# A change to a kernel

A Trainium2 kernel in raw Bass for eight cores. Each change is traced through the code before it is run; then its result is given, and at the end why.

## The inputs

From the reference program:

~~~python
kernel_name = 'mk_seq_preln_d1_jaxref_1024_888129'
def setup_inputs(seed: int = 0):
    np.random.seed(seed)
    _w = jnp.asarray
    def _L0_attn_setup():
        import jax, jax.numpy as jnp
        import numpy as np
        B, N, DIM = (2, 4096, 1024)
        H, DH, F = (16, 64, 256)
        key = jax.random.key(seed)
        ks = jax.random.split(key, 12)
        s = 1.0 / np.sqrt(DIM)
        inp = {'x': jax.random.normal(ks[0], (B, N, DIM), jnp.float32), 'Wq': jax.random.normal(ks[1], (DIM, H * DH), jnp.float32) * s, 'bq': jax.random.normal(ks[2], (H * DH,), jnp.float32) * 0.02, 'Wk': jax.random.normal(ks[3], (DIM, H * DH), jnp.float32) * s, 'bk': jax.random.normal(ks[4], (H * DH,), jnp.float32) * 0.02, 'Wv': jax.random.normal(ks[5], (DIM, H * DH), jnp.float32) * s, 'bv': jax.random.normal(ks[6], (H * DH,), jnp.float32) * 0.02, 'Wproj': jax.random.normal(ks[7], (H * DH, DIM), jnp.float32) * s, 'bproj': jax.random.normal(ks[8], (DIM,), jnp.float32) * 0.02, 'wq_feat': jax.random.normal(ks[9], (DH, F), jnp.float32) / np.sqrt(DH), 'wk_feat': jax.random.normal(ks[10], (DH, F), jnp.float32) / np.sqrt(DH)}
        return inp
    _L0_attn_in = _L0_attn_setup()
    def _L0_ffn_setup():
        import jax, jax.numpy as jnp
        import numpy as np
        D_MODEL = 1024
        D_FF = 4096
        NUM_EXPERTS = 8
        B, N = (16, 1024)
        key = jax.random.key(seed)
        ks = jax.random.split(key, 7)
        s_in = 1.0 / np.sqrt(D_MODEL)
        s_ff = 1.0 / np.sqrt(D_FF)
        return {'x': jax.random.normal(ks[0], (B, N, D_MODEL), dtype=jnp.float32), 'Wr': jax.random.uniform(ks[1], (D_MODEL, NUM_EXPERTS), jnp.float32, -s_in, s_in), 'br': jax.random.uniform(ks[2], (NUM_EXPERTS,), jnp.float32, -s_in, s_in), 'W1': jax.random.uniform(ks[3], (NUM_EXPERTS, D_MODEL, D_FF), jnp.float32, -s_in, s_in), 'b1': jax.random.uniform(ks[4], (NUM_EXPERTS, D_FF), jnp.float32, -s_in, s_in), 'W2': jax.random.uniform(ks[5], (NUM_EXPERTS, D_FF, D_MODEL), jnp.float32, -s_ff, s_ff), 'b2': jax.random.uniform(ks[6], (NUM_EXPERTS, D_MODEL), jnp.float32, -s_ff, s_ff)}
    _L0_ffn_in = _L0_ffn_setup()
    _d = {
        "L0_attn_x": _L0_attn_in["x"],
        "L0_attn_Wq": _L0_attn_in["Wq"],
        "L0_attn_bq": _L0_attn_in["bq"],
        "L0_attn_Wk": _L0_attn_in["Wk"],
        "L0_attn_bk": _L0_attn_in["bk"],
        "L0_attn_Wv": _L0_attn_in["Wv"],
        "L0_attn_bv": _L0_attn_in["bv"],
        "L0_attn_Wproj": _L0_attn_in["Wproj"],
        "L0_attn_bproj": _L0_attn_in["bproj"],
        "L0_attn_wq_feat": _L0_attn_in["wq_feat"],
        "L0_attn_wk_feat": _L0_attn_in["wk_feat"],
        "L0_ffn_Wr": _L0_ffn_in["Wr"],
        "L0_ffn_br": _L0_ffn_in["br"],
        "L0_ffn_W1": _L0_ffn_in["W1"],
        "L0_ffn_b1": _L0_ffn_in["b1"],
        "L0_ffn_W2": _L0_ffn_in["W2"],
        "L0_ffn_b2": _L0_ffn_in["b2"],
    }
    _x0 = _d["L0_attn_x"]
    _d["L0_attn_x"] = jax.random.normal(jax.random.fold_in(jax.random.key(seed), 1), (8, 8192, 1024), dtype=_x0.dtype)
    del _x0
    return _d
~~~

## The kernel

This version passes the check below. Parts that the changes do not touch are left out, as marked.

~~~python
import contextlib
import numpy as np
import ml_dtypes
import concourse.bass as bass
import concourse.mybir as mybir
from concourse.bass_utils import run_bass_kernel_spmd
F32 = mybir.dt.float32
BF16 = mybir.dt.bfloat16
I32 = mybir.dt.int32
AF = mybir.ActivationFunctionType
ALU = mybir.AluOpType
AXX = mybir.AxisListType.X
N_CORES = 8
SEQ = 8192
D = 1024
H = 16
FD = 256
DFF = 4096
NEXP = 8
TG = 512
NG = SEQ // TG
NSUB = SEQ // 128
NU = 8 * NG
TC = 256
NCT = SEQ // TC
LAG_Q = 7
LAG_N = 10
LAG_P = 18
RING = 11
NSLOT = NU + LAG_P + 4
KB = 1024
SMALL0 = 16512
MAIN0 = 20352
MAIN_END = MAIN0 + 204 * KB
# ... lines 35 to 41 left out
def build_program():
    nc = bass.Bass("TRN2", target_bir_lowering=False)
    x_d = nc.dram_tensor("x", [SEQ, D], F32, kind="ExternalInput")
    wq_d = nc.dram_tensor("wq", [D, D], F32, kind="ExternalInput")
    wk_d = nc.dram_tensor("wk", [D, D], F32, kind="ExternalInput")
    wv_d = nc.dram_tensor("wv", [D, D], F32, kind="ExternalInput")
    wp_d = nc.dram_tensor("wp", [D, D], F32, kind="ExternalInput")
    bc_d = nc.dram_tensor("bcols", [128, 16], F32, kind="ExternalInput")
    bvr_d = nc.dram_tensor("bvrep", [128, D], F32, kind="ExternalInput")
    bpr_d = nc.dram_tensor("bprep", [128, D], F32, kind="ExternalInput")
    wqf_d = nc.dram_tensor("wqf", [128, FD], F32, kind="ExternalInput")
    wkf_d = nc.dram_tensor("wkf", [128, FD], F32, kind="ExternalInput")
    wr_d = nc.dram_tensor("wr", [128, 512], F32, kind="ExternalInput")
    rc_d = nc.dram_tensor("rconst", [128, 24], F32, kind="ExternalInput")
    w1_d = nc.dram_tensor("w1", [NEXP * D, DFF], F32, kind="ExternalInput")
    b1_d = nc.dram_tensor("b1", [NEXP * 128, 32], F32, kind="ExternalInput")
    w2_d = nc.dram_tensor("w2", [NEXP * DFF, D], F32, kind="ExternalInput")
    b2_d = nc.dram_tensor("b2", [NEXP, D], F32, kind="ExternalInput")
    eye_d = nc.dram_tensor("eyebf", [128, 128], BF16, kind="ExternalInput")
    eyef_d = nc.dram_tensor("eyef", [128, 128], F32, kind="ExternalInput")
    out_d = nc.dram_tensor("out", [SEQ, D], F32, kind="ExternalOutput")
    x1_scr = nc.dram_tensor("x1scr", [SEQ, D], F32, kind="Internal")
    xn_scr = nc.dram_tensor("xnscr", [NG, 128, 8, TG], BF16, kind="Internal")
    y_scr = nc.dram_tensor("yscr", [SEQ, D], BF16, kind="Internal")
    ds_scr = nc.dram_tensor("dsscr", [NG, H, TG], F32, kind="Internal")
    di_scr = nc.dram_tensor("discr", [NG, H, TG], F32, kind="Internal")
    ctx = contextlib.ExitStack()
    def at(name, shape, dt, off):
        return nc.alloc_sbuf_tensor_at(name, shape, dt, offset=off)
    small_at = [SMALL0]
    def small(name, shape, dt):
        n = 4 * int(np.prod(shape[1:]))
        t = at(name, shape, dt, small_at[0])
        small_at[0] += (n + 31) // 32 * 32
        assert small_at[0] <= MAIN0
        return t
    def main(name, shape, dt, kb):
        return at(name, shape, dt, MAIN0 + int(kb * KB))
    def sem(name):
        return ctx.enter_context(nc.semaphore(name))
# ... lines 82 to 103 left out
    mvy = small("mvy", [128, 8], F32)
    lnvy = small("lnvy", [128, 4], F32)
    rstdy = small("rstdy", [128, 4], F32)
    wk = main("wk_s", [128, 8, D], BF16, 0)
    wv = main("wv_s", [128, 8, D], BF16, 16)
    wq = main("wq_s", [128, 8, D], BF16, 32)
    wp = main("wp_s", [128, 8, D], BF16, 48)
# ... lines 111 to 118 left out
    dinvb = main("dinvb", [128, 8, TG], F32, 0)
    attT = [main(f"attT{i}", [128, 8, TG], BF16, 16 + 8 * i) for i in range(2)]
    qT = main("qT", [128, 8, TG], BF16, 80)
    xb = [main(f"xb{i}", [128, D], F32, 88 + 4 * i) for i in range(8)]
    wr = main("wr_s", [128, 512], F32, 120)
    qp = [main(f"qp{i}", [128, 2048], BF16, 128.25 + 4 * i) for i in range(RING)]
# ... lines 125 to 127 left out
    wqf = main("wqf_s", [128, FD], BF16, b0 + 0.25)
    wkf = main("wkf_s", [128, FD], BF16, b0 + 0.75)
    ctxT = main("ctxT", [128, 32, 64], BF16, b0 + 1.25)
    ks = main("ks", [128, 32, 32], BF16, b0 + 5.25)
    bprep = main("bprep_s", [128, D], F32, b0 + 7.25)
    dsb = main("dsb", [128, TG], F32, b0 + 11.25)
    dre = main("dre", [64, 64], F32, b0 + 13.25)
    drr = main("drr", [64, 64], F32, b0 + 13.5)
# ... lines 136 to 143 left out
    PF = [ctx.enter_context(nc.psum_tensor(f"pf{i}", [128, 1024], F32)) for i in range(2)]
    PK = ctx.enter_context(nc.psum_tensor("pk", [128, 512], F32))
    PV = ctx.enter_context(nc.psum_tensor("pv", [128, 512], F32))
    PC = ctx.enter_context(nc.psum_tensor("pc", [128, 512], F32))
    PT = ctx.enter_context(nc.psum_tensor("pt", [128, 512], F32))
    PTb = [b.bitcast(BF16) for b in (PT[:, :], PC[:, :], PF[1][:, 0:512], PF[1][:, 512:1024])]
    PD = PF[1][:, 0:512]
    PR = [PC[:, :], PF[1][:, 512:1024]]
    P1 = [PF[0][:, 0:256], PF[0][:, 512:768], PF[1][:, 0:256], PF[1][:, 512:768]]
    P2 = [PK[:, :], PV[:, :], PC[:, :], PT[:, :]]
    s_eye = sem("s_eye")
# ... lines 155 to 174 left out
    s_kmm = sem("s_kmm")
    s_kev = sem("s_kev")
    s_vmm = sem("s_vmm")
    s_vev = sem("s_vev")
    s_kf = sem("s_kf")
    s_kexp = sem("s_kexp")
# ... lines 181 to 183 left out
    s_cfin = sem("s_cfin")
    s_xnl = [sem(f"s_xnl{i}") for i in range(2)]
    s_qmm = sem("s_qmm")
    s_qev = sem("s_qev")
    s_qf = sem("s_qf")
    s_qexp = sem("s_qexp")
    s_dmm = sem("s_dmm")
    s_dadd = sem("s_dadd")
    s_dst = sem("s_dst")
    s_dld = sem("s_dld")
    s_drc = sem("s_drc")
    s_dist = sem("s_dist")
    s_dbc = [sem(f"s_dbc{i}") for i in range(2)]
    s_n = sem("s_n")
    s_att = sem("s_att")
# ... lines 199 to 201 left out
    s_x1 = sem("s_x1")
    s_x1st = [sem(f"s_x1st{i}") for i in range(8)]
    s_vy = sem("s_vy")
    s_rstdy = sem("s_rstdy")
    s_yaff = sem("s_yaff")
    s_ysm = sem("s_ysm")
    s_wr = sem("s_wr")
    s_yst = [sem(f"s_yst{i}") for i in range(8)]
# ... lines 210 to 214 left out
    s_gw1 = [sem(f"s_gw1_{i}") for i in range(5)]
# ... lines 216 to 221 left out
    s_oc = sem("s_oc")
    s_ost = [sem(f"s_ost{i}") for i in range(3)]
    N_CONST = 3
    def sp_prog(sp):
        def load_xa(n):
            if n >= 8:
                sp.wait_ge(s_aff, n - 7)
            sp.dma_start(out=xa[n % 8][:, :], in_=x_d[n * 128:(n + 1) * 128, :]
                         ).then_inc(s_xa[n % 8], 16)
        def load_xn(g):
            sp.wait_ge(s_xst[g % 2], 16 * (NG // 2))
            if g < 2:
                sp.wait_ge(s_vmm, 8 * (NG - 1 + g))
            else:
                sp.wait_ge(s_qmm, 8 * (g - 1))
            sp.dma_start(out=xnT[g % 2][:, :, :], in_=xn_scr[g]).then_inc(s_xnl[g % 2], 16)
        sp.dma_start(out=eye[:, :], in_=eye_d[:, :]).then_inc(s_eye, 16)
        for n in range(4):
            load_xa(n)
        sp.dma_start(out=bcols[:, :], in_=bc_d[:, :]).then_inc(s_bc, 16)
        sp.wait_ge(s_wk[1], 16)
        sp.dma_start(out=bvrep[:, :], in_=bvr_d[:, :]).then_inc(s_bv, 16)
# ... lines 244 to 248 left out
        sp.dma_start(out=bprep[:, :], in_=bpr_d[:, :]).then_inc(s_const, 16)
        sp.dma_start(out=eyef[:, :], in_=eyef_d[:, :]).then_inc(s_const, 16)
        sp.dma_start(out=rc[:, :], in_=rc_d[:, :]).then_inc(s_const, 16)
# ... lines 252 to 268 left out
        load_xn(0)
        load_xn(1)
        for u in range(NSLOT + 1):
            if u % 4 == 1 and 0 <= (u - 5) // 4 < 2 * NG:
                hf = (u - 5) // 4
                g, r0 = hf // 2, 2 * (hf % 2)
                sp.wait_ge(s_dadd, hf + 1)
                for r in (r0, r0 + 1):
                    sp.dma_start(out=ds_scr[g, 4 * r:4 * r + 4, :], in_=dsb[r:128:32, :]
                                 ).then_inc(s_dst, 16)
                sp.wait_ge(s_dst, 32 * (hf + 1))
                sp.dma_start(out=dre[:, :], in_=ds_scr[g, 4 * r0:4 * r0 + 8, :]
                             .rearrange("h (a b) -> (h a) b", b=64)).then_inc(s_dld, 16)
            if u % 4 == 3 and 0 <= (u - 7) // 4 < 2 * NG:
                hf = (u - 7) // 4
                g, h0 = hf // 2, 8 * (hf % 2)
                sp.wait_ge(s_drc, hf + 1)
                sp.dma_start(out=di_scr[g, h0:h0 + 8, :].rearrange("h (a b) -> (h a) b", b=64),
                             in_=drr[:, :]).then_inc(s_dist, 16)
                sp.wait_ge(s_dist, 16 * (hf + 1))
                if hf == 0:
                    sp.wait_ge(s_kmm, NU)
                if hf >= 2:
                    sp.wait_ge(s_att, 4 * (hf - 1))
                for par in range(2):
                    sp.dma_start(out=dinvb[64 * par:64 * par + 64, h0 // 2:h0 // 2 + 4, :],
                                 in_=di_scr[g, h0 + par:h0 + 8:2, :].partition_broadcast(64)
                                 ).then_inc(s_dbc[hf % 2], 16)
            if u % 8 == 1 and 2 <= (u + 15) // 8 < NG:
                load_xn((u + 15) // 8)
            if u % 2 == 1 and 0 <= (u - 11) // 2 < NSUB:
                n = (u - 11) // 2
                if n < 8:
                    sp.wait_ge(s_cfin, 8)
                else:
                    sp.wait_ge(s_yaff, n - 7)
                    sp.wait_ge(s_x1st[n % 8], 16 * (n // 8))
                sp.dma_start(out=xb[n % 8][:, :], in_=x_d[n * 128:(n + 1) * 128, :]
                             ).then_inc(s_xb[n % 8], 16)
            if u % 2 == 0 and 0 <= (u - LAG_P - 2) // 2 < NSUB:
                n = (u - LAG_P - 2) // 2
                sp.wait_ge(s_x1, 2 * n + 2)
                sp.dma_start(out=x1_scr[n * 128:(n + 1) * 128, :], in_=xb[n % 8][:, :]
                             ).then_inc(s_x1st[n % 8], 16)
            w = u - LAG_P - 6
            if w >= 0 and w % 4 < 2 and w // 4 < NSUB // 2:
                n = 2 * (w // 4) + w % 4
                sp.wait_ge(s_yaff, n + 1)
                sp.dma_start(out=y_scr[n * 128:(n + 1) * 128, :], in_=y[n % 8][:, :]
                             ).then_inc(s_yst[n % 8], 16)
            if u == 3:
                sp.wait_ge(s_cfin, 8)
                sp.dma_start(out=wr[:, :], in_=wr_d[:, :]).then_inc(s_wr, 16)
            if u == NU + 4:
                sp.wait_ge(s_qmm, NU)
                sp.wait_ge(s_qf, 2 * NU)
                for t in range(3):
                    load_yt(sp, t)
                for n in range(3):
                    load_x1(sp, n)
        for t in range(NCT):
            if t + 3 < NCT:
                sp.wait_ge(s_f1, F1_DONE[t])
# ... lines 332 to 341 left out
    def load_yt(sp, t):
        for n in (2 * t, 2 * t + 1):
            sp.wait_ge(s_yst[n % 8], 16 * (n // 8 + 1))
        sp.dma_start_transpose(out=ytc[t % 3][:, :, :], in_=y_scr[t * TC:(t + 1) * TC, :]
                               ).then_inc(s_ytc[t % 3], 16)
    def load_x1(sp, n):
        sp.wait_ge(s_x1st[n % 8], 16 * (n // 8 + 1))
        sp.dma_start(out=x1c[n % 3][:, :], in_=x1_scr[n * 128:(n + 1) * 128, :]
                     ).then_inc(s_x1c[n % 3], 16)
    def act_prog(act):
        n_ln = [0]
        def rstd_of(s_var, n_var, var, ln, out, s_out):
            act.wait_ge(s_var, n_var)
            act.activation(ln, var, AF.Ln, bias=epscol[:, :], scale=1.0).then_inc(s_ln, 1)
            n_ln[0] += 1
            act.wait_ge(s_ln, n_ln[0])
            act.activation(out, ln, AF.Exp, bias=0.0, scale=-0.5).then_inc(s_out, 1)
        def rstd_0(s):
            rstd_of(s_va, s + 1, mv[0][:, 2 * s + 1:2 * s + 2], lnv[0][:, s:s + 1],
                    rstd[0][:, s:s + 1],
                    s_rstd)
        def rstd_a(g):
            rstd_of(s_va, 4 * (g + 1), mv[g % 2][:, 1:8:2], lnv[g % 2][:, 0:4],
                    rstd[g % 2][:, 0:4], s_rstd)
        def rstd_y(j):
            s = 2 * (j % 2)
            rstd_of(s_vy, 2 * (j + 1), mvy[:, 2 * s + 1:2 * s + 4:2], lnvy[:, s:s + 2],
                    rstdy[:, s:s + 2], s_rstdy)
        def t_ev(g, p):
            n, s, half = 8 * g + p, p // 2, p % 2
            act.wait_ge(s_tp, n + 1)
            act.activation(xnT[g][:, 4 * half:4 * half + 4, s * 128:(s + 1) * 128],
                           PTb[n % 4][:, 0:512].rearrange("p (c t) -> p c t", t=128),
                           AF.Copy).then_inc(s_tev, 1)
        def k_ev(g, p):
            act.wait_ge(s_kmm, 8 * g + p + 1)
            act.activation(kT[:, p, :], PK[:, :], AF.Identity, bias=bkc[:, p:p + 1], scale=1.0
                           ).then_inc(s_kev, 1)
        def k_exp(g, p):
            n = 8 * g + p
            for par in range(2):
                act.wait_ge(s_kf, 2 * n + par + 1)
                if par == 0 and n >= 2:
                    act.wait_ge(s_ctx, n - 1)
                act.activation(kp[p % 2][:, par, :], PF[par][:, :], AF.Exp).then_inc(s_kexp, 1)
        def q_ev(n):
            act.wait_ge(s_qmm, n + 1)
            act.activation(qT[:, n % 8, :], PK[:, :], AF.Identity,
                           bias=bqc[:, n % 8:n % 8 + 1], scale=1.0).then_inc(s_qev, 1)
        def q_exp(u, fc):
            act.wait_ge(s_qf, 2 * u + fc + 1)
            if fc == 0 and u >= RING:
                act.wait_ge(s_n, u - RING + 1)
            act.activation(qp[u % RING][:, fc * 1024:(fc + 1) * 1024], PF[0][:, :], AF.Exp
                           ).then_inc(s_qexp, 1)
        act.wait_ge(s_ms, 1)
        act.activation(warm[:, :], epscol[:, :], AF.Ln, bias=epscol[:, :], scale=1.0)
        for s in range(4):
# ... lines 400 to 408 left out
        for g in range(NG):
            for p in range(8):
# ... lines 411 to 415 left out
                elif p >= 1:
                    if p == 1:
                        act.wait_ge(s_const, 16 * N_CONST)
                    q_ev(p - 1)
                if p == 4 and g + 3 < NG:
                    rstd_a(g + 3)
        for u in range(NSLOT + 1):
            if u < NU:
                q_exp(u, 0)
            if u + LAG_Q < NU:
                q_ev(u + LAG_Q)
            if u < NU:
                q_exp(u, 1)
            w = u - LAG_P - 4
            if w >= 0 and w % 4 == 0 and w < NU:
                rstd_y(w // 4)
        act.wait_ge(s_gb1, 16)
        for n, (t, fc) in enumerate(F1_ORDER):
            act.wait_ge(s_f1, n + 1)
            act.activation(hb[t % 3][:, fc, :], P1[n % 4], AF.Relu, bias=b1selT[:, fc:fc + 1],
                           scale=1.0).then_inc(s_hev, 1)
    def dve_prog(dve):
        n_d = [0]
        def mark(ins):
            n_d[0] += 1
            ins.then_inc(s_d, 1)
            return n_d[0]
# ... lines 443 to 464 left out
        def c_acc(g, p):
            dst = ctxacc[:, p * 512:(p + 1) * 512]
            dve.wait_ge(s_ctx, 8 * g + p + 1)
            if g == 0:
                dve.tensor_copy(dst, PC[0:65, :]).then_inc(s_cev, 1)
            else:
                dve.wait_ge(s_cev, 8 * (g - 1) + p + 1)
                dve.tensor_tensor(dst, PC[0:65, :], dst, ALU.add).then_inc(s_cev, 1)
        def v_ev(g, p):
            s, half = p % 4, p // 4
            if g == 0 and p == 0:
                dve.wait_ge(s_bv, 16)
            dve.wait_ge(s_vmm, 8 * g + p + 1)
            dve.tensor_tensor(v[g % 2][:, s, half * 8:half * 8 + 8, 0:64],
                              PV[:, :].rearrange("p (a b) -> p a b", b=64),
                              bvrep[:, half * 512:half * 512 + 512]
                              .rearrange("p (a b) -> p a b", b=64), ALU.add).then_inc(s_vev, 1)
        def c_fin(p):
            pv = PT[:, 0:260].rearrange("p (a b) -> p a b", b=65)
            dve.wait_ge(s_ctf, p + 1)
            dve.tensor_copy(ctxT[:, 4 * p:4 * p + 4, :], pv[:, :, 0:64])
            dve.tensor_copy(ks[:, 4 * p:4 * p + 4, p // 2], pv[:, :, 64]).then_inc(s_cfin, 1)
        def att(n):
            g, p = n // 8, n % 8
            dve.wait_ge(s_n, n + 1)
            if p % 4 == 0:
                dve.wait_ge(s_dbc[p // 4], 32 * (g + 1))
                if p == 0 and g >= 2:
                    dve.wait_ge(s_pr, 8 * (g - 1))
            dve.tensor_tensor(attT[g % 2][:, p, :], PV[:, :], dinvb[:, p, :], ALU.mult
                              ).then_inc(s_att, 1)
        def d_add(hf):
            dve.wait_ge(s_dmm, 2 * hf + 2)
            if hf >= 1:
                dve.wait_ge(s_dst, 32 * hf)
            dve.tensor_scalar(dsb[:, :], PD, 1e-6, None, ALU.add).then_inc(s_dadd, 1)
        def d_rec(hf):
            dve.wait_ge(s_dld, 16 * (hf + 1))
            if hf >= 1:
                dve.wait_ge(s_dist, 16 * hf)
            dve.reciprocal(drr[:, :], dre[:, :]).then_inc(s_drc, 1)
        def x1_ev(w):
            n, half = w // 2, w % 2
            dve.wait_ge(s_pr, w + 1)
            if half == 0:
                dve.wait_ge(s_xbp, n + 1)
            dst = xb[n % 8][:, half * 512:half * 512 + 512]
            dve.tensor_tensor(dst, PR[w % 2], dst, ALU.add).then_inc(s_x1, 1)
        def stats_y(w):
            n, half = w // 2, w % 2
            s = n % 4
            b = 12 * s
            dve.wait_ge(s_x1, w + 1)
            c = mark(dve.bn_stats(bsty[:, b + 6 * half:b + 6 * half + 6],
                                  xb[n % 8][:, half * 512:half * 512 + 512]))
            if half == 1:
                dve.wait_ge(s_d, c)
                dve.bn_aggr(mvy[:, 2 * s:2 * s + 2],
                            bsty[:, b:b + 12].rearrange("p (a b) -> p a b", b=6)
                            ).then_inc(s_vy, 1)
        def apply_y(n):
            s = n % 4
            dve.wait_ge(s_rstdy, n // 2 + 1)
            if n >= 8:
                dve.wait_ge(s_ysm, (n - 8) // 2 + 1)
                dve.wait_ge(s_yst[n % 8], 16 * (n // 8))
            dve.tensor_scalar(y[n % 8][:, :], xb[n % 8][:, :], mvy[:, 2 * s:2 * s + 1],
                              rstdy[:, s:s + 1], ALU.subtract, ALU.mult).then_inc(s_yaff, 1)
        dve.memset(epscol[:, :], 1e-5).then_inc(s_ms, 1)
        for i in range(2):
            dve.memset(v[i][:, :, :, 64:65], 1.0).then_inc(s_ms, 1)
        dve.memset(ks[:, :, :], 0.0).then_inc(s_ms, 1)
        dve.memset(ones128[:, :], 1.0).then_inc(s_ms, 1)
        dve.memset(ones32[:, :], 1.0).then_inc(s_ms, 1)
# ... lines 539 to 570 left out
        for u in range(NSLOT + 1):
            if u == 0:
                c_acc(NG - 1, 7)
                c_fin(6)
            if u == 1:
                c_fin(7)
            if 0 <= u - LAG_P - 1 < NU:
                stats_y(u - LAG_P - 1)
            w = u - LAG_P - 5
            if w >= 0 and w % 4 < 2 and w // 4 < NSUB // 2:
                apply_y(2 * (w // 4) + w % 4)
            if u % 4 == 3 and 0 <= (u - 7) // 4 < 2 * NG:
                d_rec((u - 7) // 4)
            if 0 <= u - LAG_N < NU:
                att(u - LAG_N)
            if u % 4 == 0 and 0 <= (u - 4) // 4 < 2 * NG:
                d_add((u - 4) // 4)
            if 0 <= u - LAG_P < NU:
                x1_ev(u - LAG_P)
        dve.wait_ge(s_wr, 16)
        dve.wait_ge(s_ysm, NSUB // 2)
        c = mark(dve.scalar_tensor_tensor(dsb[:, :], PT[:, :], 1.0, wr[:, :], ALU.mult,
                                          ALU.mult, accum_out=part[:, :]))
# ... lines 594 to 618 left out
    def pe_prog(pe):
# ... lines 620 to 666 left out
        def k_ctx(g, p):
            n = 8 * g + p
            pe.wait_ge(s_kexp, 2 * n + 2)
            if p == 0:
                pe.wait_ge(s_vev, 8 * (g + 1))
            if n >= 1:
                pe.wait_ge(s_cev, n)
            for par in range(2):
                for s in range(4):
                    i_c = pe.matmul(PC[0:65, par * 256:(par + 1) * 256],
                                    v[g % 2][:, s, 2 * p + par, :],
                                    kp[p % 2][:, par, s * 256:(s + 1) * 256],
                                    start=(s == 0), stop=(s == 3))
            i_c.then_inc(s_ctx, 1)
        def ctx_t(p):
            pe.wait_ge(s_cev, 8 * (NG - 1) + p + 1)
            if p >= 1:
                pe.wait_ge(s_cfin, p)
            for i in range(4):
                c0 = p * 512 + i * 128
                i_t = pe.transpose(PT[:, i * 65:(i + 1) * 65], ctxacc[:, c0:c0 + 128],
                                   eyef[0:65, 0:65])
            i_t.then_inc(s_ctf, 1)
        def q_proj(n):
            g, p = n // 8, n % 8
            if p == 0:
                pe.wait_ge(s_xnl[g % 2], 16 * (g // 2 + 1))
            if n == 0:
                pe.wait_ge(s_wq, 16)
                pe.wait_ge(s_kev, NU)
            else:
                pe.wait_ge(s_qev, n)
            for dc in range(8):
                i_q = pe.matmul(PK[:, :], wq[:, dc, p * 128:(p + 1) * 128],
                                xnT[g % 2][:, dc, :], start=(dc == 0), stop=(dc == 7))
            i_q.then_inc(s_qmm, 1)
        def q_feat(u, fc):
            if fc == 0:
                pe.wait_ge(s_qev, u + 1)
            if u == 0 and fc == 0:
                pe.wait_ge(s_kexp, 2 * NU)
            else:
                pe.wait_ge(s_qexp, 2 * u + fc)
            for par in range(2):
                i_f = pe.matmul(PF[0][:, par * 512:(par + 1) * 512],
                                wqf[64 * par:64 * par + 64, fc * 128:(fc + 1) * 128],
                                qT[64 * par:64 * par + 64, u % 8, :], start=True, stop=True)
            i_f.then_inc(s_qf, 1)
        def num(n):
            p = n % 8
            if n == 0:
                pe.wait_ge(s_cfin, 8)
                pe.wait_ge(s_vev, NU)
            else:
                pe.wait_ge(s_att, n)
            pe.wait_ge(s_qexp, 2 * n + 2)
            for fc in range(2):
                for par in range(2):
                    c0 = fc * 1024 + par * 512
                    i_n = pe.matmul(PV[64 * par:64 * par + 64, :],
                                    ctxT[:, 4 * p + 2 * par + fc, :],
                                    qp[n % RING][:, c0:c0 + 512], start=(fc == 0),
                                    stop=(fc == 1))
            i_n.then_inc(s_n, 1)
        def den(i):
            hf, k = i // 2, i % 2
            if i < 4:
                pe.wait_ge(s_cfin, 2 * i + 2)
            if k == 0 and hf >= 1:
                pe.wait_ge(s_dadd, hf)
            pe.wait_ge(s_qexp, 2 * (2 * i + 2))
            for fc in range(2):
                for j in range(4):
                    pair, par = 2 * i + j // 2, j % 2
                    c0 = fc * 1024 + par * 512
                    i_d = pe.matmul(PD[32 * j:32 * j + 32, :],
                                    ks[:, 4 * (pair % 8) + 2 * par + fc, :],
                                    qp[pair % RING][:, c0:c0 + 512],
                                    start=(k == 0 and fc == 0), stop=(k == 1 and fc == 1))
            i_d.then_inc(s_dmm, 1)
        def proj(w):
            g, s, half = w // 8, (w % 8) // 2, w % 2
            if w % 8 == 0:
                pe.wait_ge(s_att, 8 * (g + 1))
            if w == 0:
                pe.wait_ge(s_wp, 16)
            if w >= 2:
                pe.wait_ge(s_x1, w - 1)
            for dc in range(8):
                i_p = pe.matmul(PR[w % 2], attT[g % 2][:, dc, s * 128:(s + 1) * 128],
                                wp[:, dc, half * 512:half * 512 + 512],
                                start=(dc == 0), stop=(dc == 7))
            i_p.then_inc(s_pr, 1)
        def y_sum(j):
            pe.wait_ge(s_yaff, 2 * j + 2)
            if j == 0:
                pe.wait_ge(s_ms, 6)
            for half in range(2):
                for k in range(2):
                    r0 = 32 * (half + 2 * k)
                    i_s = pe.matmul(PT[r0:r0 + 32, :], ones32[:, :],
                                    y[(2 * j + k) % 8][:, half * 512:half * 512 + 512],
                                    start=(j == 0), stop=(j == NSUB // 2 - 1))
            i_s.then_inc(s_ysm, 1)
# ... lines 771 to 797 left out
                    ctx_t(p - 2)
        pe.wait_ge(s_wqf, 16)
        for u in range(NSLOT):
            if u < NU:
                q_feat(u, 0)
            if u == 0:
                k_ctx(NG - 1, 7)
                ctx_t(6)
            if u == 1:
                ctx_t(7)
            if u + LAG_Q < NU:
                q_proj(u + LAG_Q)
            if u < NU:
                q_feat(u, 1)
            if 0 <= u - LAG_N < NU:
                num(u - LAG_N)
            if u % 2 == 0 and 2 <= u < NU + 2:
                den((u - 2) // 2)
            if 0 <= u - LAG_P < NU:
                proj(u - LAG_P)
            w = u - LAG_P - 7
            if w >= 0 and w % 4 == 0 and w // 4 < NSUB // 2:
                y_sum(w // 4)
# ... lines 821 to 839 left out
        for b, (c0, cw) in enumerate(W1_BLOCKS):
# ... lines 841 to 861 left out
    def pool_prog(pool):
# ... lines 863 to 880 left out
        for n in range(NSUB):
            pool.wait_ge(s_xb[n % 8], 16 * (n // 8 + 1))
            pool.tensor_tensor(xb[n % 8][:, :], xb[n % 8][:, :], bprep[:, :], ALU.add
                               ).then_inc(s_xbp, 1)
        pool.wait_ge(s_rdve, 2)
        pool.tensor_copy(eseli[:, :], esel[:, :]).then_inc(s_idx, 1)
        pool.wait_ge(s_idx, 1)
        e = pool.value_load(eseli[0:1, 0:1])
        pool.dma_start(out=b1selT[:, :],
                       in_=b1_d.rearrange("(e p) f -> p e f", p=128)[:, bass.ds(e, 1), :]
                       ).then_inc(s_gb1, 16)
        for i in range(8):
            pool.wait_ge(s_x1st[i], 16 * (NSUB // 8))
        w1_src = w1_d.rearrange("(k p) f -> p k f", p=128)
        w2_src = w2_d.rearrange("(k p) c -> p k c", p=128)
        for b, (c0, cw) in enumerate(W1_BLOCKS):
            pool.dma_start(out=w1[:, :, c0:c0 + cw],
                           in_=w1_src[:, bass.ds(e * 8, 8), c0:c0 + cw]
                           ).then_inc(s_gw1[b], 16)
        pool.dma_start(out=b2rep[:, :],
                       in_=b2_d[bass.ds(e, 1), :].partition_broadcast(128)
                       ).then_inc(s_gb2, 16)
        for i in range(8):
            pool.wait_ge(s_yst[i], 16 * (NSUB // 8))
        for q, (f0, f1e) in enumerate(W2_BLOCKS):
            dst = w2a[:, f0:f1e, :] if f1e <= 18 else w2b[:, f0 - 18:f1e - 18, :]
# ... lines 907 to 916 left out
_NC_CACHE = {}
def _get_nc():
    if "nc" not in _NC_CACHE:
        _NC_CACHE["nc"] = build_program()
    return _NC_CACHE["nc"]
# ... lines 922 to 926 left out
    def c(a):
        return np.ascontiguousarray(np.asarray(a, dtype=f32))
    def rows(a):
        return np.ascontiguousarray(np.broadcast_to(c(a).reshape(1, -1), (128, a.size)))
    x = c(L0_attn_x)
    wqf = np.ascontiguousarray(np.concatenate([c(L0_attn_wq_feat)] * 2, axis=0))
# ... lines 933 to 959 left out
    for core in range(N_CORES):
# ... lines 961 to 964 left out
def kernel(**inputs):
    nc = _get_nc()
    in_maps = _stage_inputs(**inputs)
    res = run_bass_kernel_spmd(nc, in_maps, core_ids=list(range(N_CORES)))
    out = np.stack([np.asarray(r["out"], dtype=np.float32) for r in res.results], axis=0)
    return out
~~~

## The check

Each version is built for the chip and then run in the instruction-level simulator with its race detector on. The run must end, and the outputs must be finite and agree with the reference within bounds. A version can fail by a data race, a semaphore race, a deadlock, NaN or inf, wrong values, a read of memory that it has not written, or a refusal by the build. The simulator fills memory that was never written with NaN and refuses most reads of bytes that still belong to an earlier tile. The race detector takes semaphore waits and drains, with what follows from them, as order. Queue order serves between TensorE's matmuls and transposes, except in the row-tile case below; on another engine it does not order a compute instruction's write after an earlier compute instruction's read, whatever the distance. It also counts as data races, when nothing orders them, two engines on one PSUM bank and 32-partition quadrant, reads included; two matmuls from different row tiles of one tiling mode into one bank and quadrant; and two Pool instructions in which different Q7 cores both read or both write the same 16 partitions, the cores being counted from each operand's start partition. A wait on an engine's compute instruction covers its earlier compute instructions. Most reads of SBUF or PSUM bytes last written under another tensor's name are refused, padding included.

## Change 1, to the kernel above

~~~diff
--- before.py
+++ after.py
@@ -27,7 +27,8 @@
 LAG_N = 10
 LAG_P = 18
 RING = 11
-NSLOT = NU + LAG_P + 4
+NSLOT = NU + LAG_P + 8
+Y_ACT = range(52, 63)
 KB = 1024
 SMALL0 = 16512
 MAIN0 = 20352
@@ -63,8 +64,7 @@
     x1_scr = nc.dram_tensor("x1scr", [SEQ, D], F32, kind="Internal")
     xn_scr = nc.dram_tensor("xnscr", [NG, 128, 8, TG], BF16, kind="Internal")
     y_scr = nc.dram_tensor("yscr", [SEQ, D], BF16, kind="Internal")
-    ds_scr = nc.dram_tensor("dsscr", [NG, H, TG], F32, kind="Internal")
-    di_scr = nc.dram_tensor("discr", [NG, H, TG], F32, kind="Internal")
+    di_scr = nc.dram_tensor("discr", [2 * NG, 64, 64], F32, kind="Internal")
     ctx = contextlib.ExitStack()
     def at(name, shape, dt, off):
         return nc.alloc_sbuf_tensor_at(name, shape, dt, offset=off)
@@ -104,6 +104,8 @@
     mvy = small("mvy", [128, 8], F32)
     lnvy = small("lnvy", [128, 4], F32)
     rstdy = small("rstdy", [128, 4], F32)
+    nmy = small("nmy", [128, 4], F32)
+    nmry = small("nmry", [128, 4], F32)
     wk = main("wk_s", [128, 8, D], BF16, 0)
     wv = main("wv_s", [128, 8, D], BF16, 16)
     wq = main("wq_s", [128, 8, D], BF16, 32)
@@ -147,8 +149,8 @@
     PC = ctx.enter_context(nc.psum_tensor("pc", [128, 512], F32))
     PT = ctx.enter_context(nc.psum_tensor("pt", [128, 512], F32))
     PTb = [b.bitcast(BF16) for b in (PT[:, :], PC[:, :], PF[1][:, 0:512], PF[1][:, 512:1024])]
-    PD = PF[1][:, 0:512]
-    PR = [PC[:, :], PF[1][:, 512:1024]]
+    PD = PC[:, :]
+    PX = [PV[:, :], PK[:, :]]
     P1 = [PF[0][:, 0:256], PF[0][:, 512:768], PF[1][:, 0:256], PF[1][:, 512:768]]
     P2 = [PK[:, :], PV[:, :], PC[:, :], PT[:, :]]
     s_eye = sem("s_eye")
@@ -189,8 +191,7 @@
     s_qexp = sem("s_qexp")
     s_dmm = sem("s_dmm")
     s_dadd = sem("s_dadd")
-    s_dst = sem("s_dst")
-    s_dld = sem("s_dld")
+    s_dre = sem("s_dre")
     s_drc = sem("s_drc")
     s_dist = sem("s_dist")
     s_dbc = [sem(f"s_dbc{i}") for i in range(2)]
@@ -203,7 +204,9 @@
     s_x1st = [sem(f"s_x1st{i}") for i in range(8)]
     s_vy = sem("s_vy")
     s_rstdy = sem("s_rstdy")
-    s_yaff = sem("s_yaff")
+    s_yd = sem("s_y_dve")
+    s_ya = sem("s_y_act")
+    s_nmr = sem("s_nmr")
     s_ysm = sem("s_ysm")
     s_wr = sem("s_wr")
     s_yst = [sem(f"s_yst{i}") for i in range(8)]
@@ -222,6 +225,13 @@
     s_oc = sem("s_oc")
     s_ost = [sem(f"s_ost{i}") for i in range(3)]
     N_CONST = 3
+    def wait_y(eng, n):
+        if n in Y_ACT:
+            eng.wait_ge(s_ya, n - Y_ACT[0] + 1)
+        elif n < Y_ACT[0]:
+            eng.wait_ge(s_yd, n + 1)
+        else:
+            eng.wait_ge(s_yd, n + 1 - len(Y_ACT))
     def sp_prog(sp):
         def load_xa(n):
             if n >= 8:
@@ -269,43 +279,18 @@
         load_xn(0)
         load_xn(1)
         for u in range(NSLOT + 1):
-            if u % 4 == 1 and 0 <= (u - 5) // 4 < 2 * NG:
-                hf = (u - 5) // 4
-                g, r0 = hf // 2, 2 * (hf % 2)
-                sp.wait_ge(s_dadd, hf + 1)
-                for r in (r0, r0 + 1):
-                    sp.dma_start(out=ds_scr[g, 4 * r:4 * r + 4, :], in_=dsb[r:128:32, :]
-                                 ).then_inc(s_dst, 16)
-                sp.wait_ge(s_dst, 32 * (hf + 1))
-                sp.dma_start(out=dre[:, :], in_=ds_scr[g, 4 * r0:4 * r0 + 8, :]
-                             .rearrange("h (a b) -> (h a) b", b=64)).then_inc(s_dld, 16)
-            if u % 4 == 3 and 0 <= (u - 7) // 4 < 2 * NG:
-                hf = (u - 7) // 4
-                g, h0 = hf // 2, 8 * (hf % 2)
-                sp.wait_ge(s_drc, hf + 1)
-                sp.dma_start(out=di_scr[g, h0:h0 + 8, :].rearrange("h (a b) -> (h a) b", b=64),
-                             in_=drr[:, :]).then_inc(s_dist, 16)
-                sp.wait_ge(s_dist, 16 * (hf + 1))
-                if hf == 0:
-                    sp.wait_ge(s_kmm, NU)
-                if hf >= 2:
-                    sp.wait_ge(s_att, 4 * (hf - 1))
-                for par in range(2):
-                    sp.dma_start(out=dinvb[64 * par:64 * par + 64, h0 // 2:h0 // 2 + 4, :],
-                                 in_=di_scr[g, h0 + par:h0 + 8:2, :].partition_broadcast(64)
-                                 ).then_inc(s_dbc[hf % 2], 16)
             if u % 8 == 1 and 2 <= (u + 15) // 8 < NG:
                 load_xn((u + 15) // 8)
-            if u % 2 == 1 and 0 <= (u - 11) // 2 < NSUB:
-                n = (u - 11) // 2
+            if u % 2 == 1 and 0 <= (u - LAG_P + 8) // 2 < NSUB:
+                n = (u - LAG_P + 8) // 2
                 if n < 8:
                     sp.wait_ge(s_cfin, 8)
                 else:
-                    sp.wait_ge(s_yaff, n - 7)
+                    wait_y(sp, n - 8)
                     sp.wait_ge(s_x1st[n % 8], 16 * (n // 8))
                 sp.dma_start(out=xb[n % 8][:, :], in_=x_d[n * 128:(n + 1) * 128, :]
                              ).then_inc(s_xb[n % 8], 16)
-            if u % 2 == 0 and 0 <= (u - LAG_P - 2) // 2 < NSUB:
+            if u % 2 == 1 and 0 <= (u - LAG_P - 2) // 2 < NSUB:
                 n = (u - LAG_P - 2) // 2
                 sp.wait_ge(s_x1, 2 * n + 2)
                 sp.dma_start(out=x1_scr[n * 128:(n + 1) * 128, :], in_=xb[n % 8][:, :]
@@ -313,19 +298,20 @@
             w = u - LAG_P - 6
             if w >= 0 and w % 4 < 2 and w // 4 < NSUB // 2:
                 n = 2 * (w // 4) + w % 4
-                sp.wait_ge(s_yaff, n + 1)
+                wait_y(sp, n)
                 sp.dma_start(out=y_scr[n * 128:(n + 1) * 128, :], in_=y[n % 8][:, :]
                              ).then_inc(s_yst[n % 8], 16)
             if u == 3:
                 sp.wait_ge(s_cfin, 8)
                 sp.dma_start(out=wr[:, :], in_=wr_d[:, :]).then_inc(s_wr, 16)
-            if u == NU + 4:
-                sp.wait_ge(s_qmm, NU)
-                sp.wait_ge(s_qf, 2 * NU)
-                for t in range(3):
-                    load_yt(sp, t)
-                for n in range(3):
-                    load_x1(sp, n)
+            if u in (NU + 9, NU + 11, NU + 13):
+                if u == NU + 9:
+                    sp.wait_ge(s_qmm, NU)
+                    sp.wait_ge(s_qf, 2 * NU)
+                load_yt(sp, (u - NU - 9) // 2)
+        sp.wait_ge(s_gw1[2], 16)
+        for n in range(3):
+            load_x1(sp, n)
         for t in range(NCT):
             if t + 3 < NCT:
                 sp.wait_ge(s_f1, F1_DONE[t])
@@ -367,6 +353,42 @@
             s = 2 * (j % 2)
             rstd_of(s_vy, 2 * (j + 1), mvy[:, 2 * s + 1:2 * s + 4:2], lnvy[:, s:s + 2],
                     rstdy[:, s:s + 2], s_rstdy)
+        def apply_y(n):
+            s = n % 4
+            c = 2 * (n - Y_ACT[0])
+            act.activation(nmy[:, s:s + 1], mvy[:, 2 * s:2 * s + 1], AF.Copy, bias=0.0,
+                           scale=-1.0).then_inc(s_nmr, 1)
+            act.wait_ge(s_rstdy, n // 2 + 1)
+            act.wait_ge(s_nmr, c + 1)
+            act.activation(nmry[:, s:s + 1], nmy[:, s:s + 1], AF.Identity, bias=0.0,
+                           scale=rstdy[:, s:s + 1]).then_inc(s_nmr, 1)
+            act.wait_ge(s_nmr, c + 2)
+            act.wait_ge(s_ysm, (n - 8) // 2 + 1)
+            act.wait_ge(s_yst[n % 8], 16 * (n // 8))
+            act.activation(y[n % 8][:, :], xb[n % 8][:, :], AF.Identity,
+                           bias=nmry[:, s:s + 1], scale=rstdy[:, s:s + 1]).then_inc(s_ya, 1)
+        def d_regroup(hf):
+            act.wait_ge(s_dadd, hf + 1)
+            if hf >= 1:
+                act.wait_ge(s_drc, hf)
+            act.dma_start(out=dre[:, :],
+                          in_=dsb[0:128:16, :].rearrange("h (a b) -> h a b", b=64)
+                          ).then_inc(s_dre, 16)
+        def d_store(hf):
+            act.wait_ge(s_drc, hf + 1)
+            act.dma_start(out=di_scr[hf], in_=drr[:, :]).then_inc(s_dist, 16)
+        def d_spread(hf):
+            h0 = 4 * (hf % 2)
+            act.wait_ge(s_dist, 16 * (hf + 1))
+            if hf == 0:
+                act.wait_ge(s_kmm, NU)
+            if hf >= 2:
+                act.wait_ge(s_att, 4 * (hf - 1))
+            for par in range(2):
+                act.dma_start(out=dinvb[64 * par:64 * par + 64, h0:h0 + 4, :],
+                              in_=di_scr[hf, 32 * par:32 * par + 32, :]
+                              .rearrange("(c a) b -> c (a b)", a=8).partition_broadcast(64)
+                              ).then_inc(s_dbc[hf % 2], 16)
         def t_ev(g, p):
             n, s, half = 8 * g + p, p // 2, p % 2
             act.wait_ge(s_tp, n + 1)
@@ -386,13 +408,13 @@
                 act.activation(kp[p % 2][:, par, :], PF[par][:, :], AF.Exp).then_inc(s_kexp, 1)
         def q_ev(n):
             act.wait_ge(s_qmm, n + 1)
-            act.activation(qT[:, n % 8, :], PK[:, :], AF.Identity,
+            act.activation(qT[:, n % 8, :], PX[(n - LAG_Q) % 2] if n >= LAG_Q else PK[:, :], AF.Identity,
                            bias=bqc[:, n % 8:n % 8 + 1], scale=1.0).then_inc(s_qev, 1)
         def q_exp(u, fc):
             act.wait_ge(s_qf, 2 * u + fc + 1)
             if fc == 0 and u >= RING:
                 act.wait_ge(s_n, u - RING + 1)
-            act.activation(qp[u % RING][:, fc * 1024:(fc + 1) * 1024], PF[0][:, :], AF.Exp
+            act.activation(qp[u % RING][:, fc * 1024:(fc + 1) * 1024], PF[fc][:, :], AF.Exp
                            ).then_inc(s_qexp, 1)
         act.wait_ge(s_ms, 1)
         act.activation(warm[:, :], epscol[:, :], AF.Ln, bias=epscol[:, :], scale=1.0)
@@ -420,15 +442,23 @@
                 if p == 4 and g + 3 < NG:
                     rstd_a(g + 3)
         for u in range(NSLOT + 1):
-            if u < NU:
-                q_exp(u, 0)
             if u + LAG_Q < NU:
                 q_ev(u + LAG_Q)
             if u < NU:
+                q_exp(u, 0)
                 q_exp(u, 1)
+            if u % 4 == 0 and 4 <= u <= NU:
+                d_regroup(u // 4 - 1)
+            if u % 4 == 1 and 5 <= u <= NU + 1:
+                d_store((u - 5) // 4)
+            if u % 4 == 2 and 6 <= u <= NU + 2:
+                d_spread((u - 6) // 4)
             w = u - LAG_P - 4
             if w >= 0 and w % 4 == 0 and w < NU:
                 rstd_y(w // 4)
+                for n in (w // 2, w // 2 + 1):
+                    if n in Y_ACT:
+                        apply_y(n)
         act.wait_ge(s_gb1, 16)
         for n, (t, fc) in enumerate(F1_ORDER):
             act.wait_ge(s_f1, n + 1)
@@ -483,7 +513,7 @@
             pv = PT[:, 0:260].rearrange("p (a b) -> p a b", b=65)
             dve.wait_ge(s_ctf, p + 1)
             dve.tensor_copy(ctxT[:, 4 * p:4 * p + 4, :], pv[:, :, 0:64])
-            dve.tensor_copy(ks[:, 4 * p:4 * p + 4, p // 2], pv[:, :, 64]).then_inc(s_cfin, 1)
+            dve.tensor_copy(ks[:, 4 * p:4 * p + 4, 16 * (p % 2)], pv[:, :, 64]).then_inc(s_cfin, 1)
         def att(n):
             g, p = n // 8, n % 8
             dve.wait_ge(s_n, n + 1)
@@ -491,15 +521,15 @@
                 dve.wait_ge(s_dbc[p // 4], 32 * (g + 1))
                 if p == 0 and g >= 2:
                     dve.wait_ge(s_pr, 8 * (g - 1))
-            dve.tensor_tensor(attT[g % 2][:, p, :], PV[:, :], dinvb[:, p, :], ALU.mult
+            dve.tensor_tensor(attT[g % 2][:, p, :], PX[(n + LAG_N) % 2], dinvb[:, p, :], ALU.mult
                               ).then_inc(s_att, 1)
         def d_add(hf):
-            dve.wait_ge(s_dmm, 2 * hf + 2)
+            dve.wait_ge(s_dmm, hf + 1)
             if hf >= 1:
-                dve.wait_ge(s_dst, 32 * hf)
+                dve.wait_ge(s_dre, 16 * hf)
             dve.tensor_scalar(dsb[:, :], PD, 1e-6, None, ALU.add).then_inc(s_dadd, 1)
         def d_rec(hf):
-            dve.wait_ge(s_dld, 16 * (hf + 1))
+            dve.wait_ge(s_dre, 16 * (hf + 1))
             if hf >= 1:
                 dve.wait_ge(s_dist, 16 * hf)
             dve.reciprocal(drr[:, :], dre[:, :]).then_inc(s_drc, 1)
@@ -509,7 +539,7 @@
             if half == 0:
                 dve.wait_ge(s_xbp, n + 1)
             dst = xb[n % 8][:, half * 512:half * 512 + 512]
-            dve.tensor_tensor(dst, PR[w % 2], dst, ALU.add).then_inc(s_x1, 1)
+            dve.tensor_tensor(dst, PX[(w + LAG_P + 1) % 2], dst, ALU.add).then_inc(s_x1, 1)
         def stats_y(w):
             n, half = w // 2, w % 2
             s = n % 4
@@ -529,7 +559,7 @@
                 dve.wait_ge(s_ysm, (n - 8) // 2 + 1)
                 dve.wait_ge(s_yst[n % 8], 16 * (n // 8))
             dve.tensor_scalar(y[n % 8][:, :], xb[n % 8][:, :], mvy[:, 2 * s:2 * s + 1],
-                              rstdy[:, s:s + 1], ALU.subtract, ALU.mult).then_inc(s_yaff, 1)
+                              rstdy[:, s:s + 1], ALU.subtract, ALU.mult).then_inc(s_yd, 1)
         dve.memset(epscol[:, :], 1e-5).then_inc(s_ms, 1)
         for i in range(2):
             dve.memset(v[i][:, :, :, 64:65], 1.0).then_inc(s_ms, 1)
@@ -574,19 +604,20 @@
                 c_fin(6)
             if u == 1:
                 c_fin(7)
-            if 0 <= u - LAG_P - 1 < NU:
-                stats_y(u - LAG_P - 1)
+            if u % 4 == 1 and 5 <= u <= NU + 1:
+                d_add((u - 5) // 4)
+            if u % 4 == 2 and 6 <= u <= NU + 2:
+                d_rec((u - 6) // 4)
+            if 0 <= u - LAG_N < NU:
+                att(u - LAG_N)
+            if 0 <= u - LAG_P < NU:
+                x1_ev(u - LAG_P)
+                stats_y(u - LAG_P)
             w = u - LAG_P - 5
             if w >= 0 and w % 4 < 2 and w // 4 < NSUB // 2:
-                apply_y(2 * (w // 4) + w % 4)
-            if u % 4 == 3 and 0 <= (u - 7) // 4 < 2 * NG:
-                d_rec((u - 7) // 4)
-            if 0 <= u - LAG_N < NU:
-                att(u - LAG_N)
-            if u % 4 == 0 and 0 <= (u - 4) // 4 < 2 * NG:
-                d_add((u - 4) // 4)
-            if 0 <= u - LAG_P < NU:
-                x1_ev(u - LAG_P)
+                n = 2 * (w // 4) + w % 4
+                if n not in Y_ACT:
+                    apply_y(n)
         dve.wait_ge(s_wr, 16)
         dve.wait_ge(s_ysm, NSUB // 2)
         c = mark(dve.scalar_tensor_tensor(dsb[:, :], PT[:, :], 1.0, wr[:, :], ALU.mult,
@@ -688,77 +719,91 @@
                                    eyef[0:65, 0:65])
             i_t.then_inc(s_ctf, 1)
         def q_proj(n):
-            g, p = n // 8, n % 8
+            g, p, u = n // 8, n % 8, n - LAG_Q
             if p == 0:
                 pe.wait_ge(s_xnl[g % 2], 16 * (g // 2 + 1))
             if n == 0:
                 pe.wait_ge(s_wq, 16)
                 pe.wait_ge(s_kev, NU)
+            elif u < 0:
+                pe.wait_ge(s_qev, n)
+            elif u == 0:
+                pe.wait_ge(s_vev, NU)
+            elif u < LAG_N:
+                pe.wait_ge(s_qev, n - 1)
             else:
-                pe.wait_ge(s_qev, n)
+                pe.wait_ge(s_att, u - LAG_N + 1)
             for dc in range(8):
-                i_q = pe.matmul(PK[:, :], wq[:, dc, p * 128:(p + 1) * 128],
+                i_q = pe.matmul(PX[u % 2] if u >= 0 else PK[:, :],
+                                wq[:, dc, p * 128:(p + 1) * 128],
                                 xnT[g % 2][:, dc, :], start=(dc == 0), stop=(dc == 7))
             i_q.then_inc(s_qmm, 1)
-        def q_feat(u, fc):
-            if fc == 0:
-                pe.wait_ge(s_qev, u + 1)
-            if u == 0 and fc == 0:
-                pe.wait_ge(s_kexp, 2 * NU)
-            else:
-                pe.wait_ge(s_qexp, 2 * u + fc)
-            for par in range(2):
-                i_f = pe.matmul(PF[0][:, par * 512:(par + 1) * 512],
-                                wqf[64 * par:64 * par + 64, fc * 128:(fc + 1) * 128],
-                                qT[64 * par:64 * par + 64, u % 8, :], start=True, stop=True)
-            i_f.then_inc(s_qf, 1)
+        def q_feat(u):
+            pe.wait_ge(s_qev, u + 1)
+            for fc in range(2):
+                if u >= 1:
+                    pe.wait_ge(s_qexp, 2 * u - 1 + fc)
+                elif fc == 0:
+                    pe.wait_ge(s_kexp, 2 * NU)
+                for par in range(2):
+                    i_f = pe.matmul(PF[fc][:, par * 512:(par + 1) * 512],
+                                    wqf[64 * par:64 * par + 64, fc * 128:(fc + 1) * 128],
+                                    qT[64 * par:64 * par + 64, u % 8, :], start=True, stop=True)
+                i_f.then_inc(s_qf, 1)
         def num(n):
-            p = n % 8
+            p, u = n % 8, n + LAG_N
             if n == 0:
                 pe.wait_ge(s_cfin, 8)
-                pe.wait_ge(s_vev, NU)
+            if u > LAG_P:
+                pe.wait_ge(s_x1, u - LAG_P)
             else:
-                pe.wait_ge(s_att, n)
+                pe.wait_ge(s_qev, u + LAG_Q - 1)
             pe.wait_ge(s_qexp, 2 * n + 2)
             for fc in range(2):
                 for par in range(2):
                     c0 = fc * 1024 + par * 512
-                    i_n = pe.matmul(PV[64 * par:64 * par + 64, :],
+                    i_n = pe.matmul(PX[u % 2][64 * par:64 * par + 64, :],
                                     ctxT[:, 4 * p + 2 * par + fc, :],
                                     qp[n % RING][:, c0:c0 + 512], start=(fc == 0),
                                     stop=(fc == 1))
             i_n.then_inc(s_n, 1)
-        def den(i):
-            hf, k = i // 2, i % 2
-            if i < 4:
-                pe.wait_ge(s_cfin, 2 * i + 2)
-            if k == 0 and hf >= 1:
+        def den(hf):
+            if hf == 0:
+                pe.wait_ge(s_cfin, 8)
+            else:
                 pe.wait_ge(s_dadd, hf)
-            pe.wait_ge(s_qexp, 2 * (2 * i + 2))
-            for fc in range(2):
-                for j in range(4):
-                    pair, par = 2 * i + j // 2, j % 2
-                    c0 = fc * 1024 + par * 512
-                    i_d = pe.matmul(PD[32 * j:32 * j + 32, :],
-                                    ks[:, 4 * (pair % 8) + 2 * par + fc, :],
-                                    qp[pair % RING][:, c0:c0 + 512],
-                                    start=(k == 0 and fc == 0), stop=(k == 1 and fc == 1))
+            pe.wait_ge(s_qexp, 8 * (hf + 1))
+            for k in range(2):
+                for fc in range(2):
+                    for j in range(4):
+                        pair, par = 4 * hf + 2 * (j % 2) + k, j // 2
+                        c0 = fc * 1024 + par * 512
+                        i_d = pe.matmul(PD[32 * j:32 * j + 32, :],
+                                        ks[:, 4 * (pair % 8) + 2 * par + fc, :],
+                                        qp[pair % RING][:, c0:c0 + 512],
+                                        start=(k == 0 and fc == 0),
+                                        stop=(k == 1 and fc == 1))
             i_d.then_inc(s_dmm, 1)
         def proj(w):
-            g, s, half = w // 8, (w % 8) // 2, w % 2
+            g, s, half, u = w // 8, (w % 8) // 2, w % 2, w + LAG_P
             if w % 8 == 0:
                 pe.wait_ge(s_att, 8 * (g + 1))
             if w == 0:
                 pe.wait_ge(s_wp, 16)
-            if w >= 2:
+            if u - 1 + LAG_Q < NU:
+                pe.wait_ge(s_qev, u + LAG_Q)
+            elif u - 1 - LAG_N < NU:
+                pe.wait_ge(s_att, u - LAG_N)
+            else:
                 pe.wait_ge(s_x1, w - 1)
             for dc in range(8):
-                i_p = pe.matmul(PR[w % 2], attT[g % 2][:, dc, s * 128:(s + 1) * 128],
+                i_p = pe.matmul(PX[(u + 1) % 2], attT[g % 2][:, dc, s * 128:(s + 1) * 128],
                                 wp[:, dc, half * 512:half * 512 + 512],
                                 start=(dc == 0), stop=(dc == 7))
             i_p.then_inc(s_pr, 1)
         def y_sum(j):
-            pe.wait_ge(s_yaff, 2 * j + 2)
+            wait_y(pe, 2 * j)
+            wait_y(pe, 2 * j + 1)
             if j == 0:
                 pe.wait_ge(s_ms, 6)
             for half in range(2):
@@ -798,23 +843,21 @@
                     ctx_t(p - 2)
         pe.wait_ge(s_wqf, 16)
         for u in range(NSLOT):
-            if u < NU:
-                q_feat(u, 0)
+            if 0 <= u - LAG_N < NU:
+                num(u - LAG_N)
+            if 0 <= u - LAG_P < NU:
+                proj(u - LAG_P)
+            if u + LAG_Q < NU:
+                q_proj(u + LAG_Q)
             if u == 0:
                 k_ctx(NG - 1, 7)
                 ctx_t(6)
             if u == 1:
                 ctx_t(7)
-            if u + LAG_Q < NU:
-                q_proj(u + LAG_Q)
             if u < NU:
-                q_feat(u, 1)
-            if 0 <= u - LAG_N < NU:
-                num(u - LAG_N)
-            if u % 2 == 0 and 2 <= u < NU + 2:
-                den((u - 2) // 2)
-            if 0 <= u - LAG_P < NU:
-                proj(u - LAG_P)
+                q_feat(u)
+            if u % 4 == 0 and 4 <= u <= NU:
+                den(u // 4 - 1)
             w = u - LAG_P - 7
             if w >= 0 and w % 4 == 0 and w // 4 < NSUB // 2:
                 y_sum(w // 4)
@@ -889,14 +932,14 @@
         pool.dma_start(out=b1selT[:, :],
                        in_=b1_d.rearrange("(e p) f -> p e f", p=128)[:, bass.ds(e, 1), :]
                        ).then_inc(s_gb1, 16)
-        for i in range(8):
-            pool.wait_ge(s_x1st[i], 16 * (NSUB // 8))
         w1_src = w1_d.rearrange("(k p) f -> p k f", p=128)
         w2_src = w2_d.rearrange("(k p) c -> p k c", p=128)
         for b, (c0, cw) in enumerate(W1_BLOCKS):
             pool.dma_start(out=w1[:, :, c0:c0 + cw],
                            in_=w1_src[:, bass.ds(e * 8, 8), c0:c0 + cw]
                            ).then_inc(s_gw1[b], 16)
+        for i in range(8):
+            pool.wait_ge(s_x1st[i], 16 * (NSUB // 8))
         pool.dma_start(out=b2rep[:, :],
                        in_=b2_d[bass.ds(e, 1), :].partition_broadcast(128)
                        ).then_inc(s_gb2, 16)
~~~

### Trace

1. The diff, hunk by hunk.
- `NSLOT` becomes 154; `Y_ACT` is 52..62.
- `ds_scr` goes; `di_scr` is [32,64,64]. `nmy`, `nmry` are new small tiles.
- `PD` moves to PC; projections move from `PR` to `PX = [PV, PK]`.
- `s_dst`/`s_dld` become `s_dre`; `s_yaff` splits into `s_yd`/`s_ya`; `s_nmr` and `wait_y` are new.
- SP loses the denominator DMAs; the x1 store moves to odd slots, `load_yt` to 137/139/141, `load_x1` behind `s_gw1[2]`.
- ACT gains `apply_y`, `d_regroup`, `d_store`, `d_spread`; `q_ev` reads PX, `q_exp` reads PF[fc].
- DVE: new `ks` column, reordered slot. PE: new waits and order, `den` per four pairs.
- Pool: the `s_x1st` waits move behind the w1 loads.

2. PX rotation. In slot u, `num(u-10)` and `q_proj(u+7)` use PX[u%2], and `proj(u-18)` uses PX[(u+1)%2]. Readers: att(n) takes (n+10)%2, q_ev (n-7)%2, x1_ev (w+19)%2. All agree.

3. Is each PX bank free at its write?
- num, u=10..18: the last user is q_proj at slot u-2, which is q_ev(u+5), count u+6. The wait is `u + LAG_Q - 1` = u+6. For u>18 the last user is proj at u-1, x1 count u-18, as waited.
- proj: the last user is q_proj at u-1, count u+7, as waited up to u=121 (128). For u=122..138 the user is num at u-1, count u-10: 112 at u=122, 128 at u=138. At u=139 it is proj at slot 137 (w=119), count 120 = w-1.
- q_proj, u>=10: num of the same slot, att count u-9. For u=1..9 the wait is n-1: u=1 gives 7, so q_ev(6) has left PK. u=0 waits `s_vev` 128 for PV.
No bank is written while another engine reads it.

4. PF. `q_feat(u)` fc=0 waits 2u-1, which is q_exp(u-1,0); fc=1 waits 2u. At u=0, `s_kexp` 256 frees both tensors. The two row tiles write different banks. qT[n%8]: q_ev(n) waits on q_proj(n), which PE issues after q_feat(n-8) in the slot before. Closed.

5. PC for `den`. den(0) waits `s_cfin` 8, behind every c_acc; den(hf) waits `s_dadd` hf. Quadrant j starts once, at k=0, fc=0. Full-height operands mean no row-tile clash.

6. Are the denominators in the right rows? The `ks` column is 16*(p%2), so the row is 32j+16k with k = pair%2, par = j//2 and local pair c = 2(j%2)+k. Row r of `dsb[0:128:16]` is then 4*par+c. dre partition is 8r+a. `d_spread` reads 32*par+8c+a and regroups (a b) into 512 columns: the same index. The target `h0 + c` with h0 = 4*(hf%2) matches att's p. Values are right.

7. Would the `dre` DMA be refused? Out is [64,64], in is [8,8,64]: equal counts, SBUF partitions in dim 0 only (step 16), later dims inside the row. The passing code already pairs [128,32] with [128,1,32], so ranks may differ, though only by a unit dim. The Trainium skill describes an engine count that divides both sides' slowest dims, which suits 64 against 8. It does not say what the builder demands of shapes; this stays a small risk.

8. Denominator hazards. dsb rewrite waits `s_dre` 16*hf; dre rewrite waits `s_drc` hf; drr rewrite waits `s_dist` 16*hf; the dinvb half is rewritten after att 4(hf-1), the last reader being n=4hf-5. `qp`: den reads pair n by slot n+4, while q_exp(n+11) waits on num(n) of slot n+10. The router's later write to dsb follows d_rec(31), which waited for the last regroup.

9. Deadlock? ACT slot 4hf+4 waits d_add at DVE slot 4hf+5, which needs den at PE slot 4hf+4, which needs q_exp of slot 4hf+3. DVE slot 4hf+4 needs proj of that slot, hence q_ev of ACT slot 4hf+3. d_store at ACT slot 4hf+5 waits d_rec at DVE slot 4hf+6; DVE slot 4hf+5 needs PE proj there, needing q_ev of ACT slot 4hf+4, issued before the regroup. d_spread needs att of DVE slot 4hf+5. rstd_y at slot 4j+22 needs stats at 4j+21. No ring closes. SP: the x1 store at 2n+21 waits DVE slot 2n+19; xb reload at 2n+11 waits y(n-8), about slot 2n+7. Closed.

10. `apply_y` on ACT. `mvy` is ready by `s_vy`. nmy to nmry to y is chained by `s_nmr` c+1, c+2. Does the nmry write race with y(n-4) reading it? The wait on `s_rstdy` n//2+1 is met by an ACT instruction issued after y(n-4), and covers it. rstdy's rewrite follows the `s_ln` wait in the same way. -mean*rstd as bias with scale rstd gives the same value.

11. Does DVE's bn_aggr(n) overwrite `mvy` while ACT still reads n-4? DVE no longer waits for those rows itself. n-4=52,53: ACT slot 126; den(31) at PE slot 128 waits qexp 256 from ACT slot 127; stats(56) at DVE slot 131 follows `s_pr` of PE slot 131. n-4=54,55: ACT slot 130; y_sum(27) at PE slot 133 waits `s_ya` 4; stats(58) at slot 135 follows PE slot 135. n-4=56: y_sum(28) at 137, stats(60) at 139. n-4=58,59: y_sum(29) at 141, stats(62) at 143. Closed by PE.

12. Counts: wait_y(63) needs yd 53, which is 52+1. y_sum(31) is at slot 149, the y store of 63 at 149, apply_y(63) at 148, all within 154. xb reload of n=60..63 waits `s_ya` 1..4 and the store's semaphore.

13. Pool's w1 loads no longer wait for the x1 stores. The placement of w1 is left out. It is 64 KiB; ytc plus x1c need 24 KiB, the size of xnT plus qT, the two buffers whose readers the `s_qmm`/`s_qf` waits cover. That suggests w1 at 0..64 over dinvb, attT, wq and wp, whose readers all finish before the router. If w1 touched xb, a store read could race; the printed lines do not show that. `s_gw1[2]` does not depend on later SP work.

14. Small space grows by 64 bytes; the total cannot be formed from the printed lines.

15. Weighing: no fault was found. The riskiest new access is ACT's read of `mvy` against bn_aggr, closed by `wait_y` in y_sum ahead of the next proj. Left over are the w1 placement, the DMA shape and the small area. The forecast is a pass.

Verdict before the run: it passes the check (chance of passing: 82 in 100).

### Result

The version passed the check. It also gave the right result on a Trainium2 chip.

## Why change 1 passed

A near version failed with a data race:

~~~text
PsumBankConflict: PSUM bank conflict (core 0): Activation READ(pk) and the earlier PE WRITE(pk) both use PSUM bank 4, partitions 0-31, and nothing orders them: the earlier instruction is PE instruction #4261 and engine Activation is only synchronized with PE instructions through #4240.
Prior Instruction I-13908 :  PE Matmult out=[dt.float32@pk_set:[[512, 128], [1, 512]]] in=[dt.bfloat16@xnT1_77_set+2048:[[4096, 128], [1, 512]], dt.bfloat16@wq_s_74_set+4096:[[8192, 128], [1, 128]]] start_tensor_calc=False stop_tensor_calc=False tile_size=(128, 128) tile_position=(0, 0) 
[cut]
~~~

From that version to this one:

~~~diff
--- before.py
+++ after.py
@@ -409,5 +409,5 @@
         def q_ev(n):
             act.wait_ge(s_qmm, n + 1)
-            act.activation(qT[:, n % 8, :], PK[:, :], AF.Identity,
+            act.activation(qT[:, n % 8, :], PX[(n - LAG_Q) % 2] if n >= LAG_Q else PK[:, :], AF.Identity,
                            bias=bqc[:, n % 8:n % 8 + 1], scale=1.0).then_inc(s_qev, 1)
         def q_exp(u, fc):
~~~

The easiest place to break is the bank in which a q projection meets its evacuation. `q_proj(n)` writes `PX[u % 2] if u >= 0 else PK[:, :]` with u = n - 7, and waits only `s_qev` n - 1 for u = 1 to 9. That wait covers the evacuation two projections back, so q_ev must read the same alternating bank. `PX[(n - LAG_Q) % 2] if n >= LAG_Q else PK[:, :]` does.

The near version read `PK[:, :]` for every n. There `q_proj(7)` fills PV, but `q_ev(7)` reads PK after `s_qmm` 8, while `q_proj(8)` (u = 1) writes PK having waited only for `s_qev` 7.

The message fits. The write reads xnT1 and wq at dc 4, column block 0, which is `q_proj(8)`. If #4240 closes `q_proj(7)`, then 8 matmuls of `k_ctx`, 4 transposes of `ctx_t(6)` and 4 matmuls of `q_feat(0)` follow, and dc 4 of `q_proj(8)` is #4261. The reader is very likely `q_ev(7)`; its instruction is cut.

The deciding rule is the checker's and the Trainium skill's: two engines may not use one PSUM bank and quadrant unordered. Wrong queries would follow too (not run).

The trace in hindsight. The forecast was right. Steps 2 and 3 decide it: q_ev takes (n-7)%2, and `q_proj` at u = 1 waits 7, which frees PK of `q_ev(6)`. Recounted, the other PX waits hold as well: `num` at u = 18 waits 24, `proj` at u = 138 waits 128, at u = 139 waits 120. Step 11's slots 126, 130, 133 and 135 and step 12's 53 also recount.



Step 13 rested on a guessed place and size for w1, and step 14 on a small-area total that cannot be formed. The result settles both for the check, together with step 7's doubt over the [64,64] against [8,8,64] DMA, which the build accepts and the chip runs correctly.

To carry over. When a PSUM result moves from one fixed bank to banks that alternate by slot, check that the writer and the reader of each item compute the same bank, first trips included, and that each write's wait covers the last reader of that very bank.
